# Two conditioned residual channel mixings, merged into one matrix per batch item

A Trainium2 kernel in raw Bass, and a series of changes to it. Each change is traced through the code, then its result is given.

The kernel adds the identity to both selected weight matrices of each batch item, multiplies the two on the Tensor engine, and applies the product to `x`, so that both residual steps become one matrix product. The SP queue loads `x` into `xy`, four batch items to a slot and two slots to a unit; Pool gathers `w1_rows` and fills most of `w0b`, and Vector fills the rest. The Tensor engine turns `w1_rows` through PSUM banks 0 to 5, then runs `products(k)` one block ahead of `apply(k)`, with the products in banks 6 and 7 and the results in a ring of three bank pairs. Vector and Scalar share the copies out of PSUM: `copy_w1`, `copy_m` into the `m_diag` ring, and `copy_y` back into `xy`, from which SP stores. Explicit semaphores order every step across engines.

## The reference

~~~python
import numpy as np
import jax
import jax.numpy as jnp
def _softmax(x, axis=-1):
    return jax.nn.softmax(x, axis=axis)
def _gelu(x):
    return jax.nn.gelu(x, approximate=True)
def _silu(x):
    return jax.nn.silu(x)
def _sigmoid(x):
    return jax.nn.sigmoid(x)
def _layernorm(x, axis=-1, eps=1e-05):
    m = jnp.mean(x, axis=axis, keepdims=True)
    v = jnp.var(x, axis=axis, keepdims=True)
    return (x - m) / jnp.sqrt(v + eps)
def _scatter_add(tgt, idx, src, axis=0):
    return tgt.at[idx].add(src)
def _segment_sum(src, seg, n):
    return jax.ops.segment_sum(src, seg, n)
kernel_name = 'mk_cond_resid_d2_seqx_r4_4a8c89'
def setup_inputs(seed: int=0):
    np.random.seed(seed)
    _w = jnp.asarray
    def _rec_inputs():
        import jax
        import jax.numpy as jnp
        _rk = jax.random.key(seed)
        x = -7.109e-05 + 0.9999 * jax.random.normal(jax.random.fold_in(_rk, 1), (128, 64, 512), jnp.float32)
        _lenS = 64 - jax.random.randint(jax.random.fold_in(_rk, 7), (128,), 0, max(1, 64 // 4) + 1, jnp.int32)
        _lenS2 = 64 - jax.random.randint(jax.random.fold_in(_rk, 8), (128,), 0, max(1, 64 // 4) + 1, jnp.int32)
        itok_B_0_7 = jax.random.randint(jax.random.fold_in(_rk, 11), (128,), 0, 8, jnp.int32)
        itok_B_1_198 = jax.random.randint(jax.random.fold_in(_rk, 12), (128,), 1, 199, jnp.int32)
        return (x, itok_B_0_7, itok_B_1_198)
    x, itok_B_0_7, itok_B_1_198 = _rec_inputs()
    def _L0_cond_setup():
        import jax, jax.numpy as jnp
        import numpy as np
        B, C, D, T, N_SUBJECTS = (128, 64, 64, 512, 8)
        key = jax.random.key(seed)
        kx, ks, kw = jax.random.split(key, 3)
        x = jax.random.normal(kx, (B, C, T), dtype=jnp.float32)
        subjects = jax.random.randint(ks, (B,), 0, N_SUBJECTS, dtype=jnp.int64)
        weights = jax.random.normal(kw, (N_SUBJECTS, C, D), dtype=jnp.float32) * (1.0 / C ** 0.5)
        return {'x': x, 'subjects': subjects, 'weights': weights}
    _L0_cond_all = _L0_cond_setup()
    _L0_cond_in = {k: v for k, v in _L0_cond_all.items() if k in ('weights',)}
    del _L0_cond_all
    def _L1_cond_setup():
        import jax, jax.numpy as jnp
        import numpy as np
        B, C, T = (128, 64, 512)
        S, D = (200, 64)
        key = jax.random.key(seed)
        k1, k2, k3 = jax.random.split(key, 3)
        x = jax.random.normal(k1, (B, C, T), dtype=jnp.float32)
        conditions = jax.random.randint(k2, (B,), 0, S, dtype=jnp.int64)
        weights = jax.random.normal(k3, (S, C, D), dtype=jnp.float32) / jnp.sqrt(jnp.float32(C))
        return {'x': x, 'conditions': conditions, 'weights': weights}
    _L1_cond_all = _L1_cond_setup()
    _L1_cond_in = {k: v for k, v in _L1_cond_all.items() if k in ('weights',)}
    del _L1_cond_all
    return {'x': x, 'itok_B_0_7': itok_B_0_7, 'itok_B_1_198': itok_B_1_198, 'L0_cond_weights': _L0_cond_in['weights'], 'L1_cond_weights': _L1_cond_in['weights']}
def reference(x, itok_B_0_7, itok_B_1_198, L0_cond_weights, L1_cond_weights):
    import jax
    import jax.numpy as jnp
    def _L0_cond_ref(x, subjects, weights):
        import jax, jax.numpy as jnp
        import numpy as np
        B, C, D, T, N_SUBJECTS = (128, 64, 64, 512, 8)
        w = weights[subjects]
        out = jnp.einsum('bct,bcd->bdt', x, w)
        return out
    def _L1_cond_ref(x, conditions, weights):
        import jax, jax.numpy as jnp
        import numpy as np
        B, C, T = (128, 64, 512)
        S, D = (200, 64)
        w = weights[conditions]
        return jnp.einsum('bct,bcd->bdt', x, w)
    x = x + _L0_cond_ref(x, itok_B_0_7, L0_cond_weights)
    x = x + _L1_cond_ref(x, itok_B_1_198, L1_cond_weights)
    return x
_drawn_inputs = setup_inputs
def setup_inputs(seed=0):
    import zlib
    import numpy as np
    out = dict(_drawn_inputs(seed))
    spreads = {}
    factors = {}
    for name, (base, spread) in spreads.items():
        noise = np.random.default_rng([zlib.crc32(name.encode()), seed]).standard_normal(out[name].shape)
        drawn = base * np.exp(spread * noise) if base else spread * noise
        out[name] = jnp.asarray(drawn.astype(out[name].dtype))
    for name, factor in factors.items():
        out[name] = (out[name] * factor).astype(out[name].dtype)
    return out
~~~

## The kernel

This version passes the check below.

~~~python
import concourse.bass as bass
from concourse import mybir
from contextlib import ExitStack
def kernel_body(
    nc: bass.Bass,
    x_dram: bass.AP,
    subject_dram: bass.AP,
    cond_dram: bass.AP,
    w0_dram: bass.AP,
    w1_dram: bass.AP,
    out_dram: bass.AP,
):
    fp32 = mybir.dt.float32
    i32 = mybir.dt.int32
    ALU = mybir.AluOpType
    B, C, T = x_dram.shape
    S0 = w0_dram.shape[0]
    P = 2 * C
    J = 2
    Q = C // J
    SLOT = 4
    SLOTS = B // SLOT
    UNIT = 2 * SLOT
    UNITS = B // UNIT
    BANK = 512
    assert B == P and T == BANK and UNIT * C == BANK
    ROWS = S0 * C // P
    BLOCKS = [(0, 1), (1, 1), (2, 2), (4, 2), (6, 2), (8, 4), (12, 4)]
    M_COLUMNS = 4
    M_RING = 8
    M_BANK = 6
    Y_RING = 3
    TURN = 4
    TURNS = C // TURN
    W1_RING = 6
    EARLY = 2
    POOL = mybir.EngineType.Pool
    DVE = mybir.EngineType.DVE
    HALVES = [slice(0, C), slice(C, P)]
    QUARTERS = [slice(r * Q, (r + 1) * Q) for r in range(SLOT)]
    x_view = x_dram.rearrange("(s b) (p j) t -> (b p) s (j t)", b=SLOT, j=J)
    out_view = out_dram.rearrange("(s b) (q i) t -> (b q) s (i t)", b=SLOT, i=J)
    ctx = ExitStack()
    with ctx:
        def sb(name, shape, dt):
            return ctx.enter_context(nc.sbuf_tensor(name, shape, dt))
        def sem(name):
            return ctx.enter_context(nc.semaphore(name))
        xy = sb("xy", [P, SLOTS, J * T], fp32)
        w0_rows = sb("w0_rows", [P, ROWS, C], fp32)
        w0t = sb("w0t", [P, S0 * C], fp32)
        w1_rows = sb("w1_rows", [B, C, C], fp32)
        w1 = sb("w1", [P, UNITS * SLOT, C], fp32)
        w0b = sb("w0b", [P, UNITS * SLOT, C], fp32)
        m_diag = sb("m_diag", [P, 2, M_RING, J, P], fp32)
        ident = sb("ident", [P, P], fp32)
        mask = sb("mask", [P, 2], fp32)
        cond = sb("cond", [B, 1], i32)
        subjects = sb("subjects", [1, B], i32)
        psum = ctx.enter_context(nc.psum_tensor("psum", [P, 8, BANK], fp32))
        w0_psum = psum[0:C, 7, :]
        s_cond = sem("s_cond")
        s_subjects = sem("s_subjects")
        s_w0_rows = sem("s_w0_rows")
        s_gather = sem("s_gather")
        s_gather_sent = sem("s_gather_sent")
        s_mask = sem("s_mask")
        s_zeros = sem("s_zeros")
        s_ident = sem("s_ident")
        s_w0_turned = sem("s_w0_turned")
        s_w0t = sem("s_w0t")
        s_w1_plus = sem("s_w1_plus")
        s_w1_turned = sem("s_w1_turned")
        s_w1_v = sem("s_w1_v")
        s_w1_s = sem("s_w1_s")
        s_w0b = sem("s_w0b")
        s_w0b_early = sem("s_w0b_early")
        s_m_psum = sem("s_m_psum")
        s_m_v = sem("s_m_v")
        s_m_s = sem("s_m_s")
        s_y_psum = sem("s_y_psum")
        s_y_v = sem("s_y_v")
        s_y_s = sem("s_y_s")
        s_x = [sem(f"s_x{n}") for n in range(UNITS)]
        s_out = [sem(f"s_out{n}") for n in range(UNITS)]
        block = ctx.enter_context(nc.Block())
        @block.sync
        def _(sp):
            def load(s, n):
                sp.dma_start(xy[:, s:s + n, :], x_view[:, s:s + n, :]).then_inc(s_x[s // 2], 16)
            sp.dma_start(cond[:, :], cond_dram.rearrange("(b o) -> b o", o=1)).then_inc(s_cond, 16)
            load(0, 2)
            load(2, 1)
            sp.wait_ge(s_gather_sent, 1)
            load(3, 1)
            for v in range(2, UNITS):
                load(2 * v, 2)
            def store(s, n):
                sp.wait_ge(s_y_v, 2 * (s + n))
                sp.wait_ge(s_y_s, 2 * (s + n))
                sp.dma_start(out_view[:, s:s + n, :], xy[:, s:s + n, :]).then_inc(s_out[s // 2], 16)
            for v in range(UNITS - 1):
                store(2 * v, 2)
            store(SLOTS - 2, 1)
            store(SLOTS - 1, 1)
            for v in range(UNITS):
                sp.wait_ge(s_out[v], 32 if v == UNITS - 1 else 16)
        @block.gpsimd
        def _(pool):
            nc.gpsimd.memset(ident[:, :], 0.0).then_inc(s_zeros, 1)
            pool.wait_ge(s_zeros, 1)
            nc.gpsimd.affine_select(out=ident[:, :], in_=ident[:, :], compare_op=ALU.not_equal, fill=1.0,
                                    base=0, pattern=[[-1, P]], channel_multiplier=1).then_inc(s_ident, 1)
            nc.gpsimd.memset(mask[:, :], 0.0).then_inc(s_zeros, 1)
            pool.wait_ge(s_zeros, 2)
            for r, rows in enumerate(QUARTERS):
                nc.gpsimd.memset(mask[rows, r % 2:r % 2 + 1], 1.0).then_inc(s_mask, 1)
            pool.wait_ge(s_mask, SLOT)
            pool.wait_ge(s_cond, 16)
            nc.gpsimd.indirect_dma_start(
                out=w1_rows[:, :, :].rearrange("b d e -> b (d e)"), out_offset=None,
                in_=w1_dram.rearrange("s d e -> s (d e)"),
                in_offset=bass.IndirectOffsetOnAxis(ap=cond[:, 0:1], axis=0),
                engine_sem=s_gather_sent).then_inc(s_gather, 16)
            pool.wait_ge(s_subjects, 16)
            for first in range(EARLY * UNIT, B, 2 * UNIT):
                _, picked = nc.values_load_multi_w_load_instructions(
                    subjects[0:1, first:first + 2 * UNIT], engines=(POOL,), min_val=0, max_val=S0 - 1,
                    skip_runtime_bounds_check_because="subjects index the 8 matrices")
                if first == EARLY * UNIT:
                    pool.wait_ge(s_gather, 16)
                    pool.wait_ge(s_w0t, 4)
                for n in range(2 * UNIT):
                    v, odd, r = (first + n) // UNIT, n // SLOT % 2, n % SLOT
                    nc.gpsimd.tensor_copy(w0b[HALVES[odd], v * SLOT + r, :],
                                          w0t[HALVES[odd], bass.ds(picked[n] * C, C)]).then_inc(s_w0b, 1)
        @block.tensor
        def _(pe):
            pe.wait_ge(s_ident, 1)
            pe.wait_ge(s_w0_rows, 16)
            for z in range(ROWS):
                last = nc.tensor.transpose(w0_psum[:, z * P:(z + 1) * P], w0_rows[:, z, :], ident[:, :])
            last.then_inc(s_w0_turned, 1)
            pe.wait_ge(s_w1_plus, 1)
            for n in range(TURNS):
                if n >= W1_RING:
                    before = n - W1_RING
                    pe.wait_ge((s_w1_v, s_w1_s)[before % 2], 2 * (before // 2 + 1))
                for z in range(TURN):
                    last = nc.tensor.transpose(psum[0:C, n % W1_RING, z * B:(z + 1) * B],
                                               w1_rows[:, :, n * TURN + z], ident[:, :])
                last.then_inc(s_w1_turned, 1)
            def products(k):
                first, n = BLOCKS[k]
                if first + n <= EARLY:
                    pe.wait_ge(s_w0b_early, UNIT * (first + n))
                else:
                    pe.wait_ge(s_w0b, UNIT * (first + n - EARLY))
                if k >= 1:
                    pe.wait_ge(s_m_v, 2 * k)
                    pe.wait_ge(s_m_s, 2 * k)
                for v in range(first, first + n):
                    for j in range(J):
                        for r in range(SLOT):
                            for odd, rows in enumerate(HALVES):
                                at = (v % M_COLUMNS * J + j) * C
                                last = nc.tensor.matmul(psum[QUARTERS[r], M_BANK + odd, at:at + C],
                                                        w0b[rows, v * SLOT + r, j * Q:(j + 1) * Q],
                                                        w1[rows, v * SLOT + r, :], start=True, stop=True)
                last.then_inc(s_m_psum, 1)
            def apply(k):
                first, n = BLOCKS[k]
                pe.wait_ge(s_m_v, 2 * (k + 1))
                pe.wait_ge(s_m_s, 2 * (k + 1))
                for s in range(2 * first, 2 * (first + n)):
                    v, odd = s // 2, s % 2
                    pe.wait_ge(s_x[v], 32 if v == 1 else 16)
                    if s >= Y_RING:
                        pe.wait_ge(s_y_v, 2 * (s - Y_RING + 1))
                        pe.wait_ge(s_y_s, 2 * (s - Y_RING + 1))
                    for j in range(J):
                        for h, rows in enumerate(HALVES):
                            last = nc.tensor.matmul(psum[:, 2 * (s % Y_RING) + h, :],
                                                    m_diag[rows, odd, v % M_RING, j, :],
                                                    xy[rows, s, j * T:(j + 1) * T],
                                                    start=j == 0, stop=j == J - 1)
                    last.then_inc(s_y_psum, 1)
            pe.wait_ge(s_w1_v, TURNS)
            pe.wait_ge(s_w1_s, TURNS)
            products(0)
            for k in range(len(BLOCKS)):
                if k + 1 < len(BLOCKS):
                    products(k + 1)
                apply(k)
        def copy_w1(eng, copy, done, n):
            eng.wait_ge(s_w1_turned, n + 1)
            turned = psum[0:C, n % W1_RING, :].rearrange("q (k v o r) -> q o v r k", k=TURN, o=2, r=SLOT)
            for odd, rows in enumerate(HALVES):
                copy(w1[rows, :, n * TURN:(n + 1) * TURN].rearrange("q (v r) k -> q v r k", r=SLOT),
                     turned[:, odd, :, :, :]).then_inc(done, 1)
        def copy_m(eng, scale, done, odd, k):
            first, n = BLOCKS[k]
            eng.wait_ge(s_m_psum, k + 1)
            if first + n > M_RING:
                eng.wait_ge(s_y_psum, 2 * (first + n - M_RING))
            at = first % M_COLUMNS * J * C
            to = m_diag[:, odd, first % M_RING:first % M_RING + n, :, :].rearrange(
                "q v j (i b e) -> q b (v j) i e", i=J, b=2)
            for b in range(2):
                scale(to[:, b, :, :, :],
                      psum[:, M_BANK + odd, at:at + n * J * C].rearrange("q (w e i) -> q w i e", i=J, e=Q),
                      mask[:, b:b + 1]).then_inc(done, 1)
        def copy_y(eng, copy, done, i, s):
            eng.wait_ge(s_y_psum, s + 1)
            for h, rows in enumerate(HALVES):
                copy(xy[rows, s, i * T:(i + 1) * T], psum[HALVES[i], 2 * (s % Y_RING) + h, :]).then_inc(done, 1)
        def copies(eng, copy, scale, w1_done, m_done, y_done, odd):
            for n in range(odd, TURNS, 2):
                copy_w1(eng, copy, w1_done, n)
            eng.wait_ge(s_mask, SLOT)
            copy_m(eng, scale, m_done, odd, 0)
            copy_m(eng, scale, m_done, odd, 1)
            for k, (first, n) in enumerate(BLOCKS):
                for s in range(2 * first, 2 * (first + n)):
                    copy_y(eng, copy, y_done, odd, s)
                if k + 2 < len(BLOCKS):
                    copy_m(eng, scale, m_done, odd, k + 2)
        @block.vector
        def _(dve):
            dve.wait_ge(s_ident, 1)
            dve.wait_ge(s_subjects, 16)
            dve.wait_ge(s_w0_turned, 1)
            turned = w0_psum.rearrange("q (y j s k) -> q j s k y", y=J, j=J, s=S0)
            one = ident[0:C, 0:C].rearrange("q (o k y j) -> q j o k y", o=1, y=J, j=J)
            for rows in HALVES:
                for j in range(J):
                    nc.vector.tensor_tensor(
                        w0t[rows, :].rearrange("q (s j k y) -> q j s k y", s=S0, j=J, y=J)[:, j, :, :, :],
                        turned[:, j, :, :, :],
                        one[:, j, :, :, :].to_broadcast((C, S0, Q // J, J)), ALU.add).then_inc(s_w0t, 1)
            _, picked = nc.values_load_multi_w_load_instructions(
                subjects[0:1, 0:EARLY * UNIT], engines=(DVE,), min_val=0, max_val=S0 - 1,
                skip_runtime_bounds_check_because="subjects index the 8 matrices")
            dve.wait_ge(s_w0t, 4)
            for n in range(EARLY * UNIT):
                v, odd, r = n // UNIT, n // SLOT % 2, n % SLOT
                nc.vector.tensor_copy(w0b[HALVES[odd], v * SLOT + r, :],
                                      w0t[HALVES[odd], bass.ds(picked[n] * C, C)]).then_inc(s_w0b_early, 1)
            dve.wait_ge(s_gather, 16)
            diagonal = w1_rows[:, :, :].rearrange("b d e -> b (d e)")[:, ::C + 1]
            nc.vector.tensor_scalar_add(diagonal, diagonal, 1.0).then_inc(s_w1_plus, 1)
            copies(dve, nc.vector.tensor_copy, nc.vector.tensor_scalar_mul, s_w1_v, s_m_v, s_y_v, 0)
        @block.scalar
        def _(act):
            act.dma_start(w0_rows[:, :, :], w0_dram.rearrange("s (k j) d -> (s k) j d", j=ROWS)
                          ).then_inc(s_w0_rows, 16)
            act.dma_start(subjects[:, :], subject_dram.rearrange("(o b) -> o b", o=1)).then_inc(s_subjects, 16)
            copies(act, nc.scalar.copy, nc.scalar.mul, s_w1_s, s_m_s, s_y_s, 1)
_INS = ['x', 'itok_B_0_7', 'itok_B_1_198', 'L0_cond_weights', 'L1_cond_weights']
_OUTS = [((128, 64, 512), 'float32')]
def kernel(**inputs):
    import numpy as _np
    import concourse.bacc as _bacc
    from concourse import mybir as _mybir
    from concourse.bass_utils import run_bass_kernel_spmd as _run
    nc = _bacc.Bacc("TRN2", target_bir_lowering=False, num_devices=1)
    arrays, args = {}, []
    for name in _INS:
        a = _np.ascontiguousarray(inputs[name])
        arrays[f"in_{name}_dram"] = a
        args.append(nc.dram_tensor(f"in_{name}_dram", a.shape, _mybir.dt.from_np(a.dtype), kind="ExternalInput").ap())
    for i, (shape, dtype) in enumerate(_OUTS):
        dt = _mybir.dt.from_np(_np.dtype(dtype))
        args.append(nc.dram_tensor(f"out_{i}_dram", shape, dt, kind="ExternalOutput").ap())
    kernel_body(nc, *args)
    r = _run(nc, [arrays], core_ids=[0])
    got = tuple(r.results[0][f"out_{i}_dram"] for i in range(len(_OUTS)))
    return got[0]
~~~

## The check

Each version is built for the chip and then run in the instruction-level simulator with its race detector on. The run must end, and the outputs must be finite and agree with the reference within bounds. A version can fail by a data race (a PSUM bank conflict among them), a semaphore race, a deadlock, NaN or inf, wrong values, a read of memory that it has not written, or a refusal by the build. The simulator fills memory that was never written with NaN and refuses most reads of bytes that still belong to an earlier tile.

## Change 1, to the kernel above

~~~diff
--- before.py
+++ after.py
@@ -95,16 +95,12 @@
             load(3, 1)
             for v in range(2, UNITS):
                 load(2 * v, 2)
-            def store(s, n):
-                sp.wait_ge(s_y_v, 2 * (s + n))
-                sp.wait_ge(s_y_s, 2 * (s + n))
-                sp.dma_start(out_view[:, s:s + n, :], xy[:, s:s + n, :]).then_inc(s_out[s // 2], 16)
-            for v in range(UNITS - 1):
-                store(2 * v, 2)
-            store(SLOTS - 2, 1)
-            store(SLOTS - 1, 1)
             for v in range(UNITS):
-                sp.wait_ge(s_out[v], 32 if v == UNITS - 1 else 16)
+                sp.wait_ge(s_y_v, 4 * (v + 1))
+                sp.wait_ge(s_y_s, 4 * (v + 1))
+                sp.dma_start(out_view[:, 2 * v:2 * v + 2, :], xy[:, 2 * v:2 * v + 2, :]).then_inc(s_out[v], 16)
+            for v in range(UNITS):
+                sp.wait_ge(s_out[v], 16)
         @block.gpsimd
         def _(pool):
             nc.gpsimd.memset(ident[:, :], 0.0).then_inc(s_zeros, 1)
~~~

The change stores every unit of two slots, the last one included, with one DMA, and makes every final wait on `s_out[v]` a wait for 16. Two things are to be checked: whether the waits for `4 * (v + 1)` on `s_y_v` and `s_y_s` cover every copy into the two slots of `xy`, and whether 16 on each `s_out[v]` means that all its stores have landed.

`copy_y` makes two copies per slot, one per row half, and ends each with `.then_inc(done, 1)`. Vector copies the columns of `i` = 0 and adds 2 to `s_y_v` per slot; Scalar copies those of `i` = 1 and adds 2 to `s_y_s`. Both engines are strict FIFO and take slots 0 to 31 in order.

After slots `2 * v` and `2 * v + 1` each count stands at 2 * (2v + 2), which is `4 * (v + 1)`. The two waits therefore let the DMA go only when all eight copies of the unit are complete. For v = 15 the value is 64, and 32 slots times 2 is exactly what each engine adds in all, so the last wait can be met.

`s_out` holds 16 semaphores. In the new loop `s_out[v]` is raised by one DMA, `.then_inc(s_out[v], 16)`, and this covers unit 15 with slots 30 and 31 in a single transfer. Its whole count is 16, so `sp.wait_ge(s_out[v], 16)` cannot pass part-way, and sixteen such waits cover all 32 slots.

Verdict: it passes the check.

Result: the version passed the check.

## Change 2, to the kernel above

~~~diff
--- before.py
+++ after.py
@@ -25,10 +25,10 @@
     BANK = 512
     assert B == P and T == BANK and UNIT * C == BANK
     ROWS = S0 * C // P
-    BLOCKS = [(0, 1), (1, 1), (2, 2), (4, 2), (6, 2), (8, 4), (12, 4)]
+    BLOCKS = [(0, 1), (1, 1)] + [(v, 2) for v in range(2, UNITS, 2)]
     M_COLUMNS = 4
     M_RING = 8
-    M_BANK = 6
+    M_BANKS = [6, 4] + [6] * 7
     Y_RING = 3
     TURN = 4
     TURNS = C // TURN
@@ -63,7 +63,6 @@
         s_subjects = sem("s_subjects")
         s_w0_rows = sem("s_w0_rows")
         s_gather = sem("s_gather")
-        s_gather_sent = sem("s_gather_sent")
         s_mask = sem("s_mask")
         s_zeros = sem("s_zeros")
         s_ident = sem("s_ident")
@@ -91,7 +90,7 @@
             sp.dma_start(cond[:, :], cond_dram.rearrange("(b o) -> b o", o=1)).then_inc(s_cond, 16)
             load(0, 2)
             load(2, 1)
-            sp.wait_ge(s_gather_sent, 1)
+            sp.wait_ge(s_w0b_early, EARLY * UNIT)
             load(3, 1)
             for v in range(2, UNITS):
                 load(2 * v, 2)
@@ -111,17 +110,11 @@
             pool.wait_ge(s_zeros, 1)
             nc.gpsimd.affine_select(out=ident[:, :], in_=ident[:, :], compare_op=ALU.not_equal, fill=1.0,
                                     base=0, pattern=[[-1, P]], channel_multiplier=1).then_inc(s_ident, 1)
-            nc.gpsimd.memset(mask[:, :], 0.0).then_inc(s_zeros, 1)
-            pool.wait_ge(s_zeros, 2)
-            for r, rows in enumerate(QUARTERS):
-                nc.gpsimd.memset(mask[rows, r % 2:r % 2 + 1], 1.0).then_inc(s_mask, 1)
-            pool.wait_ge(s_mask, SLOT)
             pool.wait_ge(s_cond, 16)
             nc.gpsimd.indirect_dma_start(
                 out=w1_rows[:, :, :].rearrange("b d e -> b (d e)"), out_offset=None,
                 in_=w1_dram.rearrange("s d e -> s (d e)"),
-                in_offset=bass.IndirectOffsetOnAxis(ap=cond[:, 0:1], axis=0),
-                engine_sem=s_gather_sent).then_inc(s_gather, 16)
+                in_offset=bass.IndirectOffsetOnAxis(ap=cond[:, 0:1], axis=0)).then_inc(s_gather, 16)
             pool.wait_ge(s_subjects, 16)
             for first in range(EARLY * UNIT, B, 2 * UNIT):
                 _, picked = nc.values_load_multi_w_load_instructions(
@@ -156,7 +149,7 @@
                     pe.wait_ge(s_w0b_early, UNIT * (first + n))
                 else:
                     pe.wait_ge(s_w0b, UNIT * (first + n - EARLY))
-                if k >= 1:
+                if k >= 2:
                     pe.wait_ge(s_m_v, 2 * k)
                     pe.wait_ge(s_m_s, 2 * k)
                 for v in range(first, first + n):
@@ -164,7 +157,7 @@
                         for r in range(SLOT):
                             for odd, rows in enumerate(HALVES):
                                 at = (v % M_COLUMNS * J + j) * C
-                                last = nc.tensor.matmul(psum[QUARTERS[r], M_BANK + odd, at:at + C],
+                                last = nc.tensor.matmul(psum[QUARTERS[r], M_BANKS[k] + odd, at:at + C],
                                                         w0b[rows, v * SLOT + r, j * Q:(j + 1) * Q],
                                                         w1[rows, v * SLOT + r, :], start=True, stop=True)
                 last.then_inc(s_m_psum, 1)
@@ -208,7 +201,7 @@
                 "q v j (i b e) -> q b (v j) i e", i=J, b=2)
             for b in range(2):
                 scale(to[:, b, :, :, :],
-                      psum[:, M_BANK + odd, at:at + n * J * C].rearrange("q (w e i) -> q w i e", i=J, e=Q),
+                      psum[:, M_BANKS[k] + odd, at:at + n * J * C].rearrange("q (w e i) -> q w i e", i=J, e=Q),
                       mask[:, b:b + 1]).then_inc(done, 1)
         def copy_y(eng, copy, done, i, s):
             eng.wait_ge(s_y_psum, s + 1)
@@ -217,7 +210,7 @@
         def copies(eng, copy, scale, w1_done, m_done, y_done, odd):
             for n in range(odd, TURNS, 2):
                 copy_w1(eng, copy, w1_done, n)
-            eng.wait_ge(s_mask, SLOT)
+            eng.wait_ge(s_mask, 2 * SLOT)
             copy_m(eng, scale, m_done, odd, 0)
             copy_m(eng, scale, m_done, odd, 1)
             for k, (first, n) in enumerate(BLOCKS):
@@ -227,6 +220,9 @@
                     copy_m(eng, scale, m_done, odd, k + 2)
         @block.vector
         def _(dve):
+            for r, rows in enumerate(QUARTERS):
+                for b in range(2):
+                    nc.vector.memset(mask[rows, b:b + 1], 1.0 if b == r % 2 else 0.0).then_inc(s_mask, 1)
             dve.wait_ge(s_ident, 1)
             dve.wait_ge(s_subjects, 16)
             dve.wait_ge(s_w0_turned, 1)
~~~

The change re-cuts `BLOCKS`, places block 1's products in banks 4 and 5, builds `mask` on the Vector engine, and replaces `s_gather_sent` with `s_w0b_early`. Two things are to be checked: whether `products(1)` has banks 4 and 5 to itself from its writes until `copy_m` has read them, and whether both columns of `mask` are complete before either engine scales by them.

Banks 4 and 5 have two other users. The turning of `w1_rows` reaches them through `n % W1_RING`, and `pe.wait_ge(s_w1_v, TURNS)` with its `s_w1_s` twin stands ahead of `products(0)`: each engine makes 8 turns of 2 copies, so 16 means that every `copy_w1` has read its bank. The result ring reaches them at slot 2, since 2 * (2 % 3) = 4.

`apply(0)` writes slots 0 and 1, banks 0 to 3. Slot 2 belongs to `apply(1)`, which first waits for 4 on `s_m_v` and `s_m_s`: two blocks of 2 scalings, so `copy_m` of block 1 has read banks 4 and 5. `products(2)`, back in banks 6 and 7, also waits for 4, so block 0 has been read there.

Vector writes `mask` with 4 quarters times 2 columns, 8 memsets of 1 increment each, covering all 128 rows. `eng.wait_ge(s_mask, 2 * SLOT)` asks for 8, the full total, on both engines ahead of the first `copy_m`.

Verdict: it passes the check.

Result: the version passed the check.

## Change 3, on top of change 1

~~~diff
--- before.py
+++ after.py
@@ -111,7 +111,6 @@
             pool.wait_ge(s_zeros, 2)
             for r, rows in enumerate(QUARTERS):
                 nc.gpsimd.memset(mask[rows, r % 2:r % 2 + 1], 1.0).then_inc(s_mask, 1)
-            pool.wait_ge(s_mask, SLOT)
             pool.wait_ge(s_cond, 16)
             nc.gpsimd.indirect_dma_start(
                 out=w1_rows[:, :, :].rearrange("b d e -> b (d e)"), out_offset=None,
~~~

The change removes the Pool queue's own wait on `s_mask` between the four memsets of `mask` and the wait on `s_cond`. Two things are to be checked: whether every reader of `mask` is ordered behind all four memsets by its own wait on `s_mask`, and whether the later Pool work, the gather into `w1_rows` and the copies into `w0b`, needs no ordering behind those memsets.

Each of the four `nc.gpsimd.memset(mask[rows, r % 2:r % 2 + 1], 1.0)` adds 1 to `s_mask`, and nothing else raises it. The readers are the `scale` calls of `copy_m`, behind `eng.wait_ge(s_mask, SLOT)` on both engines. A count of 4 needs all four memsets, so the first place holds.

The gather's bytes are moved by DMA engines into `w1_rows`. The copies into `w0b` are Pool instructions, and the cores' shares of sixteen partitions count from an instruction's first partition. The memset for `r` = 1 starts at 32, so core 0 writes partitions 32 to 47. The first copy, into `w0b[HALVES[0], 8, :]`, starts at 0, so core 2 writes 32 to 47.

The GPSIMD Engine Reference of the Trainium skill says that consecutive Pool instructions are no barrier between cores. Pool's waits in between are on `s_cond`, `s_subjects` and `s_gather`, which count DMAs, and on `s_w0t`, which Vector raises after `s_ident`, itself raised before these memsets. None shows the memset complete, so two cores can write the same partitions at once.

Verdict: it fails with a data race.

Result: the version failed with a data race.

~~~text
RaceCondition: Serialization hazard (Pool instruction with Q7 core 0 writing SBUF partitions 32-47 then Pool instruction with Q7 core 2 writing SBUF partitions 32-47): the earlier instruction is Pool instruction #10 and engine Pool is only synchronized with Pool instructions through #8 when the current instruction issues; two Q7 cores both reading, or both writing, the same 16 SBUF partitions at the same time can corrupt data and hang the Pool engine (seen on trn2 hardware). Make the Pool engine wait for the earlier instruction's completion before it issues the current one.
Earlier instruction:
I-145 :  PL Memset out=[dt.float32@mask_set+65:[[2, 32], [1, 1]]] mode=Const constant=1065353216  update:S[s_mask]++1
Current instruction:
[cut]
~~~

## Change 4, on top of change 2

~~~diff
--- before.py
+++ after.py
@@ -26,6 +26,7 @@
     assert B == P and T == BANK and UNIT * C == BANK
     ROWS = S0 * C // P
     BLOCKS = [(0, 1), (1, 1)] + [(v, 2) for v in range(2, UNITS, 2)]
+    NARROW = [4, 6]
     M_COLUMNS = 4
     M_RING = 8
     M_BANKS = [6, 4] + [6] * 7
@@ -34,11 +35,14 @@
     TURNS = C // TURN
     W1_RING = 6
     EARLY = 2
+    WARM = 34
+    WARM_PARTS = [(1, 6), (5, 4), (9, 4), (12, 3), (15, 2)]
     POOL = mybir.EngineType.Pool
     DVE = mybir.EngineType.DVE
     HALVES = [slice(0, C), slice(C, P)]
     QUARTERS = [slice(r * Q, (r + 1) * Q) for r in range(SLOT)]
     x_view = x_dram.rearrange("(s b) (p j) t -> (b p) s (j t)", b=SLOT, j=J)
+    narrow_view = out_dram.rearrange("(p h) c t -> (h c) p t", h=2)
     out_view = out_dram.rearrange("(s b) (q i) t -> (b q) s (i t)", b=SLOT, i=J)
     ctx = ExitStack()
     with ctx:
@@ -98,8 +102,18 @@
                 sp.wait_ge(s_y_v, 2 * (s + n))
                 sp.wait_ge(s_y_s, 2 * (s + n))
                 sp.dma_start(out_view[:, s:s + n, :], xy[:, s:s + n, :]).then_inc(s_out[s // 2], 16)
-            for v in range(UNITS - 1):
-                store(2 * v, 2)
+            def store_narrow(v):
+                sp.wait_ge(s_y_v, 4 * (v + 1))
+                sp.wait_ge(s_y_s, 4 * (v + 1))
+                sp.dma_start(narrow_view[:, SLOT * v:SLOT * (v + 1), :],
+                             xy[:, 2 * v:2 * v + 2, :].rearrange("q s (a t) -> q (s a) t", a=2)
+                             ).then_inc(s_out[v], 16)
+            for k, (first, n) in enumerate(BLOCKS):
+                for v in range(first, min(first + n, UNITS - 1)):
+                    if k in NARROW:
+                        store_narrow(v)
+                    else:
+                        store(2 * v, 2)
             store(SLOTS - 2, 1)
             store(SLOTS - 1, 1)
             for v in range(UNITS):
@@ -134,6 +148,13 @@
             for z in range(ROWS):
                 last = nc.tensor.transpose(w0_psum[:, z * P:(z + 1) * P], w0_rows[:, z, :], ident[:, :])
             last.then_inc(s_w0_turned, 1)
+            def warm(n):
+                for z in range(n):
+                    nc.tensor.transpose(psum[0:C, z % W1_RING, 0:P], w0_rows[:, z % ROWS, :], ident[:, :])
+            warm(WARM)
+            for parts, n in WARM_PARTS:
+                pe.wait_ge(s_gather, parts)
+                warm(n)
             pe.wait_ge(s_w1_plus, 1)
             for n in range(TURNS):
                 if n >= W1_RING:
@@ -178,19 +199,48 @@
                                                     xy[rows, s, j * T:(j + 1) * T],
                                                     start=j == 0, stop=j == J - 1)
                     last.then_inc(s_y_psum, 1)
+            def apply_narrow(k):
+                first, n = BLOCKS[k]
+                pe.wait_ge(s_m_v, 2 * (k + 1))
+                pe.wait_ge(s_m_s, 2 * (k + 1))
+                for s in range(2 * first, 2 * (first + n)):
+                    v, a = s // 2, s % 2
+                    pe.wait_ge(s_x[v], 16)
+                    pe.wait_ge(s_y_v, 2 * (s - Y_RING + 1))
+                    pe.wait_ge(s_y_s, 2 * (s - Y_RING + 1))
+                    for j in range(J):
+                        for h in range(2):
+                            r = 2 * a + h
+                            for odd, columns in enumerate(HALVES):
+                                last = nc.tensor.matmul(psum[columns, 2 * (s % Y_RING) + h, :],
+                                                        m_diag[QUARTERS[r], odd, v % M_RING, j, 0:C],
+                                                        xy[QUARTERS[r], 2 * v + odd, j * T:(j + 1) * T],
+                                                        start=j == 0, stop=j == J - 1)
+                    last.then_inc(s_y_psum, 1)
             pe.wait_ge(s_w1_v, TURNS)
             pe.wait_ge(s_w1_s, TURNS)
             products(0)
             for k in range(len(BLOCKS)):
                 if k + 1 < len(BLOCKS):
                     products(k + 1)
-                apply(k)
+                if k in NARROW:
+                    apply_narrow(k)
+                else:
+                    apply(k)
         def copy_w1(eng, copy, done, n):
             eng.wait_ge(s_w1_turned, n + 1)
             turned = psum[0:C, n % W1_RING, :].rearrange("q (k v o r) -> q o v r k", k=TURN, o=2, r=SLOT)
             for odd, rows in enumerate(HALVES):
                 copy(w1[rows, :, n * TURN:(n + 1) * TURN].rearrange("q (v r) k -> q v r k", r=SLOT),
                      turned[:, odd, :, :, :]).then_inc(done, 1)
+        def copy_m_narrow(eng, copy, done, odd, k):
+            first, n = BLOCKS[k]
+            eng.wait_ge(s_m_psum, k + 1)
+            eng.wait_ge(s_y_psum, 2 * (first + n - M_RING))
+            at = first % M_COLUMNS * J * C
+            copy(m_diag[:, odd, first % M_RING:first % M_RING + n, :, 0:C],
+                 psum[:, M_BANKS[k] + odd, at:at + n * J * C].rearrange("q (v j e) -> q v j e", v=n, j=J)
+                 ).then_inc(done, 2)
         def copy_m(eng, scale, done, odd, k):
             first, n = BLOCKS[k]
             eng.wait_ge(s_m_psum, k + 1)
@@ -207,6 +257,14 @@
             eng.wait_ge(s_y_psum, s + 1)
             for h, rows in enumerate(HALVES):
                 copy(xy[rows, s, i * T:(i + 1) * T], psum[HALVES[i], 2 * (s % Y_RING) + h, :]).then_inc(done, 1)
+        def copy_y_narrow(eng, copy, done, odd, s):
+            v, a = s // 2, s % 2
+            eng.wait_ge(s_y_psum, s + 1)
+            for h, rows in enumerate(HALVES):
+                if a == 0 and h == 1:
+                    eng.wait_ge(s_y_psum, s + 2)
+                copy(xy[rows, 2 * v + odd, a * T:(a + 1) * T],
+                     psum[HALVES[odd], 2 * (s % Y_RING) + h, :]).then_inc(done, 1)
         def copies(eng, copy, scale, w1_done, m_done, y_done, odd):
             for n in range(odd, TURNS, 2):
                 copy_w1(eng, copy, w1_done, n)
@@ -215,8 +273,13 @@
             copy_m(eng, scale, m_done, odd, 1)
             for k, (first, n) in enumerate(BLOCKS):
                 for s in range(2 * first, 2 * (first + n)):
-                    copy_y(eng, copy, y_done, odd, s)
-                if k + 2 < len(BLOCKS):
+                    if k in NARROW:
+                        copy_y_narrow(eng, copy, y_done, odd, s)
+                    else:
+                        copy_y(eng, copy, y_done, odd, s)
+                if k + 2 in NARROW:
+                    copy_m_narrow(eng, copy, m_done, odd, k + 2)
+                elif k + 2 < len(BLOCKS):
                     copy_m(eng, scale, m_done, odd, k + 2)
         @block.vector
         def _(dve):
~~~

The change gives blocks 4 and 6 a narrow path with 32-row matmuls and their own copies and stores, and adds warm-up transposes paced by `s_gather`. Two things are to be checked: whether the waits on `s_gather` below 16 are sound for what follows them, and whether `copy_y_narrow` overwrites rows of `xy` only after every `apply_narrow` matmul that reads them.

The gather ends with `.then_inc(s_gather, 16)`. By the Trainium skill's page on DMA bandwidth and descriptors, each of 16 engines adds its own 1 when its share lands, and only the full 16 says that the data is there. `WARM_PARTS` makes the Tensor queue wait for 1, 5, 9, 12 and 15. Its first `pe.wait_ge(s_gather, parts)`, for 1, can pass with fifteen shares outstanding. That is a semaphore race, and the four later waits are of the same kind.

Only the check's rule is broken. `warm` reads `w0_rows` and `ident`, both already waited for, and writes banks 0 to 5, which no engine reads before `s_w1_turned`. The turns of `w1_rows` stand behind `s_w1_plus`, which Vector raises after waiting for 16. A chip would not be harmed.

At the second place, step `a` = 0 reads quarters 0 and 1 and step `a` = 1 quarters 2 and 3. `copy_y_narrow` writes the upper half at `a` = 0 only after `eng.wait_ge(s_y_psum, s + 2)`. That place holds, so the partial waits alone sink the version.

Verdict: it fails with a semaphore race.

Result: the version failed with a semaphore race.

~~~text
SemaphoreRace: PE (I-1322) waits for semaphore $103 s_gather >= 1, which can be met part-way through Pool (I-148) (incremented it to 16): on hardware the wait may pass before all of it has landed.
~~~

## Change 5, on top of change 2

~~~diff
--- before.py
+++ after.py
@@ -34,6 +34,8 @@
     TURNS = C // TURN
     W1_RING = 6
     EARLY = 2
+    TICKS = 18
+    WARM = 3
     POOL = mybir.EngineType.Pool
     DVE = mybir.EngineType.DVE
     HALVES = [slice(0, C), slice(C, P)]
@@ -64,6 +66,7 @@
         s_w0_rows = sem("s_w0_rows")
         s_gather = sem("s_gather")
         s_mask = sem("s_mask")
+        s_tick = sem("s_tick")
         s_zeros = sem("s_zeros")
         s_ident = sem("s_ident")
         s_w0_turned = sem("s_w0_turned")
@@ -134,6 +137,10 @@
             for z in range(ROWS):
                 last = nc.tensor.transpose(w0_psum[:, z * P:(z + 1) * P], w0_rows[:, z, :], ident[:, :])
             last.then_inc(s_w0_turned, 1)
+            for n in range(TICKS):
+                pe.wait_ge(s_tick, n + 1)
+                for z in range(WARM):
+                    nc.tensor.transpose(psum[0:C, z, 0:P], w0_rows[:, z, :], ident[:, :])
             pe.wait_ge(s_w1_plus, 1)
             for n in range(TURNS):
                 if n >= W1_RING:
@@ -251,6 +258,11 @@
             act.dma_start(w0_rows[:, :, :], w0_dram.rearrange("s (k j) d -> (s k) j d", j=ROWS)
                           ).then_inc(s_w0_rows, 16)
             act.dma_start(subjects[:, :], subject_dram.rearrange("(o b) -> o b", o=1)).then_inc(s_subjects, 16)
+            act.wait_ge(s_w0_rows, 16)
+            for n in range(TICKS):
+                if n >= 1:
+                    act.wait_ge(s_tick, n)
+                nc.scalar.copy(w1[:, 0:ROWS, :], w0_rows[:, :, :]).then_inc(s_tick, 1)
             copies(act, nc.scalar.copy, nc.scalar.mul, s_w1_s, s_m_s, s_y_s, 1)
 _INS = ['x', 'itok_B_0_7', 'itok_B_1_198', 'L0_cond_weights', 'L1_cond_weights']
 _OUTS = [((128, 64, 512), 'float32')]
~~~

The change adds 18 chained Scalar copies of `w0_rows` into the start of `w1`, each releasing three warm-up transposes through `s_tick`. Two things are to be checked: whether every scratch write to `w1` is ordered before the `copy_w1` writes of both engines, and whether the warm-up transposes into banks 0 to 2 touch no PSUM data that is still to be read.

The 18 copies write `w1[:, 0:ROWS, :]`, and each after the first waits on `s_tick` for the one before it. The Tensor queue waits for `n + 1` with `n` up to 17, so it passes the loop only at 18, when every scratch write is complete. Its first `last.then_inc(s_w1_turned, 1)` comes after that.

`copy_w1` starts with `eng.wait_ge(s_w1_turned, n + 1)`: at least 1 on Vector, at least 2 on Scalar. Both engines therefore write `w1` behind all 18 copies. Their 16 turns of 4 columns on both halves then replace every scratch value before `products(0)`. Scalar's chain needs only `s_w0_rows` and its own ticks, so the Tensor queue's waits are always met.

The warm-up transposes write banks 0 to 2. The only PSUM data pending then is `w0_psum` in bank 7, which Vector reads. Banks 0 to 2 are first read after `s_w1_turned`, and by then the Tensor engine has overwritten all 512 columns of the turned bank, as its matmuls complete in program order.

Verdict: it passes the check.

Result: the version passed the check.

## Change 6, on top of change 2

~~~diff
--- before.py
+++ after.py
@@ -26,6 +26,7 @@
     assert B == P and T == BANK and UNIT * C == BANK
     ROWS = S0 * C // P
     BLOCKS = [(0, 1), (1, 1)] + [(v, 2) for v in range(2, UNITS, 2)]
+    NARROW = [4, 6]
     M_COLUMNS = 4
     M_RING = 8
     M_BANKS = [6, 4] + [6] * 7
@@ -39,6 +40,7 @@
     HALVES = [slice(0, C), slice(C, P)]
     QUARTERS = [slice(r * Q, (r + 1) * Q) for r in range(SLOT)]
     x_view = x_dram.rearrange("(s b) (p j) t -> (b p) s (j t)", b=SLOT, j=J)
+    narrow_view = out_dram.rearrange("(p h) c t -> (h c) p t", h=2)
     out_view = out_dram.rearrange("(s b) (q i) t -> (b q) s (i t)", b=SLOT, i=J)
     ctx = ExitStack()
     with ctx:
@@ -98,8 +100,18 @@
                 sp.wait_ge(s_y_v, 2 * (s + n))
                 sp.wait_ge(s_y_s, 2 * (s + n))
                 sp.dma_start(out_view[:, s:s + n, :], xy[:, s:s + n, :]).then_inc(s_out[s // 2], 16)
-            for v in range(UNITS - 1):
-                store(2 * v, 2)
+            def store_narrow(v):
+                sp.wait_ge(s_y_v, 4 * (v + 1))
+                sp.wait_ge(s_y_s, 4 * (v + 1))
+                sp.dma_start(narrow_view[:, SLOT * v:SLOT * (v + 1), :],
+                             xy[:, 2 * v:2 * v + 2, :].rearrange("q s (a t) -> q (s a) t", a=2)
+                             ).then_inc(s_out[v], 16)
+            for k, (first, n) in enumerate(BLOCKS):
+                for v in range(first, min(first + n, UNITS - 1)):
+                    if k in NARROW:
+                        store_narrow(v)
+                    else:
+                        store(2 * v, 2)
             store(SLOTS - 2, 1)
             store(SLOTS - 1, 1)
             for v in range(UNITS):
@@ -178,19 +190,48 @@
                                                     xy[rows, s, j * T:(j + 1) * T],
                                                     start=j == 0, stop=j == J - 1)
                     last.then_inc(s_y_psum, 1)
+            def apply_narrow(k):
+                first, n = BLOCKS[k]
+                pe.wait_ge(s_m_v, 2 * (k + 1))
+                pe.wait_ge(s_m_s, 2 * (k + 1))
+                for s in range(2 * first, 2 * (first + n)):
+                    v, a = s // 2, s % 2
+                    pe.wait_ge(s_x[v], 16)
+                    pe.wait_ge(s_y_v, 2 * (s - Y_RING + 1))
+                    pe.wait_ge(s_y_s, 2 * (s - Y_RING + 1))
+                    for j in range(J):
+                        for h in range(2):
+                            r = 2 * a + h
+                            for odd, columns in enumerate(HALVES):
+                                last = nc.tensor.matmul(psum[columns, 2 * (s % Y_RING) + h, :],
+                                                        m_diag[QUARTERS[r], odd, v % M_RING, j, 0:C],
+                                                        xy[QUARTERS[r], 2 * v + odd, j * T:(j + 1) * T],
+                                                        start=j == 0, stop=j == J - 1)
+                    last.then_inc(s_y_psum, 1)
             pe.wait_ge(s_w1_v, TURNS)
             pe.wait_ge(s_w1_s, TURNS)
             products(0)
             for k in range(len(BLOCKS)):
                 if k + 1 < len(BLOCKS):
                     products(k + 1)
-                apply(k)
+                if k in NARROW:
+                    apply_narrow(k)
+                else:
+                    apply(k)
         def copy_w1(eng, copy, done, n):
             eng.wait_ge(s_w1_turned, n + 1)
             turned = psum[0:C, n % W1_RING, :].rearrange("q (k v o r) -> q o v r k", k=TURN, o=2, r=SLOT)
             for odd, rows in enumerate(HALVES):
                 copy(w1[rows, :, n * TURN:(n + 1) * TURN].rearrange("q (v r) k -> q v r k", r=SLOT),
                      turned[:, odd, :, :, :]).then_inc(done, 1)
+        def copy_m_narrow(eng, copy, done, odd, k):
+            first, n = BLOCKS[k]
+            eng.wait_ge(s_m_psum, k + 1)
+            eng.wait_ge(s_y_psum, 2 * (first + n - M_RING))
+            at = first % M_COLUMNS * J * C
+            copy(m_diag[:, odd, first % M_RING:first % M_RING + n, :, 0:C],
+                 psum[:, M_BANKS[k] + odd, at:at + n * J * C].rearrange("q (v j e) -> q v j e", v=n, j=J)
+                 ).then_inc(done, 2)
         def copy_m(eng, scale, done, odd, k):
             first, n = BLOCKS[k]
             eng.wait_ge(s_m_psum, k + 1)
@@ -207,6 +248,14 @@
             eng.wait_ge(s_y_psum, s + 1)
             for h, rows in enumerate(HALVES):
                 copy(xy[rows, s, i * T:(i + 1) * T], psum[HALVES[i], 2 * (s % Y_RING) + h, :]).then_inc(done, 1)
+        def copy_y_narrow(eng, copy, done, odd, s):
+            v, a = s // 2, s % 2
+            eng.wait_ge(s_y_psum, s + 1)
+            for h, rows in enumerate(HALVES):
+                if a == 0 and h == 1:
+                    eng.wait_ge(s_y_psum, s + 2)
+                copy(xy[rows, 2 * v + odd, a * T:(a + 1) * T],
+                     psum[HALVES[odd], 2 * (s % Y_RING) + h, :]).then_inc(done, 1)
         def copies(eng, copy, scale, w1_done, m_done, y_done, odd):
             for n in range(odd, TURNS, 2):
                 copy_w1(eng, copy, w1_done, n)
@@ -215,8 +264,13 @@
             copy_m(eng, scale, m_done, odd, 1)
             for k, (first, n) in enumerate(BLOCKS):
                 for s in range(2 * first, 2 * (first + n)):
-                    copy_y(eng, copy, y_done, odd, s)
-                if k + 2 < len(BLOCKS):
+                    if k in NARROW:
+                        copy_y_narrow(eng, copy, y_done, odd, s)
+                    else:
+                        copy_y(eng, copy, y_done, odd, s)
+                if k + 2 in NARROW:
+                    copy_m_narrow(eng, copy, m_done, odd, k + 2)
+                elif k + 2 < len(BLOCKS):
                     copy_m(eng, scale, m_done, odd, k + 2)
         @block.vector
         def _(dve):
~~~

The change gives blocks 4 and 6 a narrow path, with 32-row matmuls on undoubled `m_diag` columns and separate copies and stores. Two things are to be checked: whether `copy_y_narrow` overwrites rows of `xy` only after every `apply_narrow` matmul that reads them, and whether the batch and channel that each row of `xy` then holds match `narrow_view`.

In `apply_narrow`, step `a` multiplies quarters `r = 2 * a + h` of both slots of the unit. Step 0 thus reads rows 0 to 63 and step 1 rows 64 to 127, each over both `j` halves. `copy_y_narrow` at `a` = 0 writes rows 0 to 63 after `s + 1`, when step 0 is complete, and rows 64 to 127 only after `eng.wait_ge(s_y_psum, s + 2)`, when step 1 is too. At `a` = 1 its wait for `s + 1` already covers both steps.

That extra wait closes no circle: step `s + 1` needs copies only through step `s - 2`, by `2 * (s - Y_RING + 1)` taken at `s + 1`.

After the copies, row h * 64 + c, slot 2v + odd, half `a` of `xy` holds channel c of batch 4(2v + odd) + 2a + h, since `m_diag` columns `0:C` keep the channels in order. The store's index `(s a)` selects p = 4v + 2 * odd + a, and `narrow_view` places partition h * 64 + c at batch 2p + h = 8v + 4 * odd + 2a + h. The two are equal.

Verdict: it passes the check.

Result: the version passed the check.

## Change 7, on top of change 1

~~~diff
--- before.py
+++ after.py
@@ -30,9 +30,9 @@
     M_RING = 8
     M_BANK = 6
     Y_RING = 3
-    TURN = 4
+    TURN = 8
     TURNS = C // TURN
-    W1_RING = 6
+    W1_RING = 3
     EARLY = 2
     POOL = mybir.EngineType.Pool
     DVE = mybir.EngineType.DVE
@@ -140,10 +140,11 @@
             pe.wait_ge(s_w1_plus, 1)
             for n in range(TURNS):
                 if n >= W1_RING:
-                    before = n - W1_RING
-                    pe.wait_ge((s_w1_v, s_w1_s)[before % 2], 2 * (before // 2 + 1))
+                    pe.wait_ge(s_w1_v, J * (n - W1_RING + 1))
+                    pe.wait_ge(s_w1_s, J * (n - W1_RING + 1))
                 for z in range(TURN):
-                    last = nc.tensor.transpose(psum[0:C, n % W1_RING, z * B:(z + 1) * B],
+                    bank = 2 * (n % W1_RING) + z // 4
+                    last = nc.tensor.transpose(psum[0:C, bank, (z % 4) * B:(z % 4 + 1) * B],
                                                w1_rows[:, :, n * TURN + z], ident[:, :])
                 last.then_inc(s_w1_turned, 1)
             def products(k):
@@ -181,19 +182,21 @@
                                                     xy[rows, s, j * T:(j + 1) * T],
                                                     start=j == 0, stop=j == J - 1)
                     last.then_inc(s_y_psum, 1)
-            pe.wait_ge(s_w1_v, TURNS)
-            pe.wait_ge(s_w1_s, TURNS)
+            pe.wait_ge(s_w1_v, J * TURNS)
+            pe.wait_ge(s_w1_s, J * TURNS)
             products(0)
             for k in range(len(BLOCKS)):
                 if k + 1 < len(BLOCKS):
                     products(k + 1)
                 apply(k)
-        def copy_w1(eng, copy, done, n):
+        def copy_w1(eng, copy, done, odd, n):
             eng.wait_ge(s_w1_turned, n + 1)
-            turned = psum[0:C, n % W1_RING, :].rearrange("q (k v o r) -> q o v r k", k=TURN, o=2, r=SLOT)
-            for odd, rows in enumerate(HALVES):
-                copy(w1[rows, :, n * TURN:(n + 1) * TURN].rearrange("q (v r) k -> q v r k", r=SLOT),
-                     turned[:, odd, :, :, :]).then_inc(done, 1)
+            bank = 2 * (n % W1_RING)
+            part = slice(n * TURN // J, (n + 1) * TURN // J)
+            turned = psum[0:C, bank:bank + 2, :].rearrange("q y (z i v o r) -> q o i v r (y z)", z=2, i=J, o=2, r=SLOT)
+            to = w1[HALVES[odd], :, :].rearrange("q (v r) (i e) -> q i v r e", r=SLOT, i=J)
+            for i in range(J):
+                copy(to[:, i, :, :, part], turned[:, odd, i, :, :, :]).then_inc(done, 1)
         def copy_m(eng, scale, done, odd, k):
             first, n = BLOCKS[k]
             eng.wait_ge(s_m_psum, k + 1)
@@ -204,15 +207,15 @@
                 "q v j (i b e) -> q b (v j) i e", i=J, b=2)
             for b in range(2):
                 scale(to[:, b, :, :, :],
-                      psum[:, M_BANK + odd, at:at + n * J * C].rearrange("q (w e i) -> q w i e", i=J, e=Q),
+                      psum[:, M_BANK + odd, at:at + n * J * C].rearrange("q (w i e) -> q w i e", i=J, e=Q),
                       mask[:, b:b + 1]).then_inc(done, 1)
         def copy_y(eng, copy, done, i, s):
             eng.wait_ge(s_y_psum, s + 1)
             for h, rows in enumerate(HALVES):
                 copy(xy[rows, s, i * T:(i + 1) * T], psum[HALVES[i], 2 * (s % Y_RING) + h, :]).then_inc(done, 1)
         def copies(eng, copy, scale, w1_done, m_done, y_done, odd):
-            for n in range(odd, TURNS, 2):
-                copy_w1(eng, copy, w1_done, n)
+            for n in range(TURNS):
+                copy_w1(eng, copy, w1_done, odd, n)
             eng.wait_ge(s_mask, SLOT)
             copy_m(eng, scale, m_done, odd, 0)
             copy_m(eng, scale, m_done, odd, 1)
~~~

The change turns `w1_rows` eight columns at a time over bank pairs, has both engines copy half of each turn, and reorders the columns of `w1`. Two things are to be checked: whether the Vector and Scalar reads of the same `turned` banks, and their reuse, are properly ordered, and whether the `(i e)` order written by `copy_w1` is the one `copy_m` reads.

`copies` now runs `for n in range(TURNS)` on both engines, and each `copy_w1` reads `psum[0:C, bank:bank + 2, :]`: partitions 0 to 63 of the same two banks, Vector for `odd` = 0 and Scalar for `odd` = 1. Both start on the same event, `eng.wait_ge(s_w1_turned, n + 1)`, and neither waits on the other's `s_w1_v` or `s_w1_s`.

At `n` = 0 both therefore read bank 0 with nothing between them. Their columns differ, but the Trainium skill's PSUM page says that two engines on one bank and quadrant collide, read against read included, and that colliding reads mostly return wrong data. Reuse by the Tensor engine is ordered: each engine adds 2 per turn, and turn 3 waits for 2 on both counts.

The column order agrees. Transpose z puts column 8n + 4y + 2z' + i in bank y, and `copy_w1` writes it at i * 32 + 4n + 2y + z'. `copy_m` reads `(w i e)`, the same order. The version breaks on the unordered reads of the shared banks, from the first turn on.

Verdict: it fails with a data race.

Result: the version failed with a data race.

~~~text
PsumBankConflict: PSUM bank conflict (core 0): Activation READ(psum) and the earlier DVE READ(psum) both use PSUM bank 0, partitions 0-31, and nothing orders them: the earlier instruction is DVE instruction #23 and engine Activation is only synchronized with DVE instructions through #21. Two engines may not access one 2048-byte PSUM bank within the same 32-partition quadrant at the same time, reads included and whether or not their bytes overlap (here partitions 0-63 on DVE and 0-63 on Activation): the bank is one single-ported RAM per partition and the hardware does not arbitrate. On trn2 the NEFF runs to completion and NRT reports TRAINIUM_NC_ERROR_TYPE_PSUM_COLLISION (NRT_EXEC_COMPLETED_WITH_ERR, code 1004), a colliding read can return corrupted data and a colliding Activation or DVE write is mostly dropped; measured for every pairing of a PE write, an Activation read or write and a DVE read or write in one block, clean across quadrants and across banks. Order the two with a semaphore wait, or put them on different banks. (neuron-cc's scheduler fences such pairs, in a pass concourse does not run; Tile serializes the accesses to each PSUM bank.)
[cut]
~~~
